# A change to a kernel

A Trainium2 kernel in raw Bass. Each change is traced through the code before it is run; then its result is given, and at the end why.

## The inputs

From the reference program:

~~~python
kernel_name = 'mk_lm_tower_d2_tok_ids256_r4_20ade0'
~~~

The reference program's inputs, by name, type and shape:

~~~text
x: int32 [2, 2048]
L0_tok_ple_table: float32 [32000, 512]
L0_attn_ln1_g: float32 [64]
L0_attn_ln1_b: float32 [64]
L0_attn_qkv_w: float32 [64, 192]
L0_attn_qkv_b: float32 [192]
L0_attn_bias_table: float32 [1023]
L0_attn_scale: float32 []
L0_attn_proj_w: float32 [64, 64]
L0_attn_proj_b: float32 [64]
L0_attn_ln2_g: float32 [64]
L0_attn_ln2_b: float32 [64]
L0_ffn_gate_w: float32 [64, 8]
L0_ffn_gate_b: float32 [8]
L0_ffn_w1: float32 [8, 64, 256]
L0_ffn_b1: float32 [8, 256]
L0_ffn_w2: float32 [8, 256, 64]
L0_ffn_b2: float32 [8, 64]
L1_attn_Wq: float32 [64, 64]
L1_attn_Wk: float32 [64, 64]
L1_attn_Wv: float32 [64, 64]
L1_attn_Wo: float32 [64, 64]
L1_ffn_Wq_pk: float32 [64, 512]
L1_ffn_pk_keys: float32 [2, 64, 8, 32]
L1_ffn_Wq: float32 [64, 512]
L1_ffn_keys_table: float32 [32768, 64]
L1_ffn_values_table: float32 [32768, 64]
L1_ffn_Wo: float32 [512, 64]
~~~

## The kernel

This version passes the check below. Parts that the changes do not touch are left out, as marked.

~~~python
from contextlib import ExitStack
import concourse.bass as bass
from concourse import mybir
ALU = mybir.AluOpType
ACT = mybir.ActivationFunctionType
AX = mybir.AxisListType
F32 = mybir.dt.float32
BF16 = mybir.dt.bfloat16
I32 = mybir.dt.int32
U32 = mybir.dt.uint32
U16 = mybir.dt.uint16
P = 128
D = 64
B, N = 2, 2048
TILES = B * N // P
BT = N // P
CH = 512
# ... lines 18 to 21 left out
E, F = 8, 256
CAP = 5 * B * N // (4 * E)
HEADS, NK, TOPK = 8, 64, 16
REACH = N - P
WIDE = REACH + N
# ... lines 27 to 32 left out
def bcast(ap, axis, shape):
    return ap.unsqueeze(axis).to_broadcast(shape)
class Link:
    def __init__(self, eng, sem):
        self.eng, self.sem, self.n = eng, sem, 0
    def __call__(self, ins):
        self.mark(ins)
        self.wait()
    def mark(self, ins):
        self.n += 1
        ins.then_inc(self.sem, 1)
    def wait(self):
        self.eng.wait_ge(self.sem, self.n)
    def restart(self):
        self.eng.wait_ge(self.sem, self.n)
        self.eng.sem_clear(self.sem)
        self.n = 0
def hold(eng, started, sem, value):
    value = eng.to_reg(value)
    eng.wait_ge(started, 1)
    eng.wait_ge(sem, value)
def layer_norm(nc, dve, link, src, dst, sq, st, s_var, s_std, n, affine=None):
    full = [P, TILES, D]
# ... lines 56 to 60 left out
    nc.vector.tensor_scalar(st[:, 1, :], st[:, 1, :], 1.0 / D, EPS, ALU.mult, ALU.add).then_inc(s_var, 1)
# ... lines 62 to 66 left out
        link(nc.vector.tensor_tensor(dst, dst, bcast(gain, 1, full), ALU.mult))
        link(nc.vector.tensor_tensor(dst, dst, bcast(shift, 1, full), ALU.add))
def root(nc, act, st, s_var, s_std, n):
    act.wait_ge(s_var, n)
    nc.scalar.activation(st[:, 2, :], st[:, 1, :], ACT.Sqrt).then_inc(s_std, 1)
def build(nc, A, out):
    with ExitStack() as whole:
        def sb(name, shape, dt=F32, ctx=whole):
            return ctx.enter_context(nc.sbuf_tensor(name, shape, dt))
        def ps(name, shape, dt=F32, ctx=whole):
            return ctx.enter_context(nc.psum_tensor(name, shape, dt))
        def sem(name, ctx=whole):
            return ctx.enter_context(nc.semaphore(name))
        h = sb("h", [P, TILES, D])
        xn = sb("xn", [P, TILES, D])
        xT = sb("xT", [P, TILES * P])
        st = sb("st", [P, 4, TILES])
        ident = sb("ident", [P, P])
        ident16 = sb("ident16", [P, P], BF16)
# ... lines 86 to 91 stand in the diff
                for g in range(TILES // 4):
                    if g >= 2:
                        pe.wait_ge(s_cp, g - 1)
                    for k in range(4):
                        last = nc.tensor.transpose(tp[g % 2][0:D, k * P:(k + 1) * P], xn[:, 4 * g + k, :], ident[:, :])
                    last.then_inc(s_tr, 1)
            def on_act():
                for g in range(TILES // 4):
                    act.wait_ge(s_tr, g + 1)
                    nc.scalar.activation(xT[0:D, g * CH:(g + 1) * CH], tp[g % 2][0:D, :], ACT.Copy).then_inc(s_cp, 1)
            return on_pe if phase == "pe" else on_act
        with ExitStack() as c:
            ids = sb("ids", [P, TILES], I32, c)
            idf = sb("idf", [P, TILES], F32, c)
# ... lines 106 to 117 stand in the diff
                dve.wait_ge(s_ids, 16)
                link(nc.vector.tensor_copy(idf[:, :], ids[:, :]))
                link(nc.vector.tensor_scalar(wrap[:, :], idf[:, :], 0.0, float(VOCAB), ALU.is_lt, ALU.mult))
                link(nc.vector.tensor_tensor(idf[:, :], idf[:, :], wrap[:, :], ALU.add))
                link(nc.vector.tensor_scalar(idf[:, :], idf[:, :], 0.0, float(VOCAB - 1), ALU.max, ALU.min))
# ... lines 123 to 129 stand in the diff
            def _(pool):
                nc.gpsimd.iota(rci[:, :], [[P, BT]], base=0, channel_multiplier=1).then_inc(s_iota, 1)
                nc.gpsimd.memset(ident[:, :], 0.0).then_inc(s_fill, 1)
                nc.gpsimd.memset(ident16[:, :], 0.0).then_inc(s_fill, 1)
                nc.gpsimd.memset(causal[:, :], 0.0).then_inc(s_fill, 1)
                pool.wait_ge(s_fill, 3)
                nc.gpsimd.affine_select(out=ident[:, :], in_=ident[:, :], compare_op=ALU.not_equal, fill=1.0,
                                        base=0, pattern=[[-1, P]], channel_multiplier=1)
                nc.gpsimd.affine_select(out=ident16[:, :], in_=ident16[:, :], compare_op=ALU.not_equal, fill=1.0,
                                        base=0, pattern=[[-1, P]], channel_multiplier=1)
                nc.gpsimd.affine_select(out=causal[:, :], in_=causal[:, :], compare_op=ALU.is_ge, fill=FAR,
                                        base=REACH, pattern=[[-1, WIDE]], channel_multiplier=1).then_inc(s_started, 1)
                pool.wait_ge(s_rows, 1)
                for t in range(TILES):
                    pool.indirect_dma_start(h[:, t, :], None, A["ple"],
                                            bass.IndirectOffsetOnAxis(ap=rows[:, t:t + 1], axis=0)).then_inc(s_tok, 16)
                pool.wait_ge(s_tok, 16 * TILES)
        def biased_attention(c, load, w0, wp, qkb, v_bias, proj_bias, table, scale, dest):
# ... lines 148 to 163 left out
            with ExitStack() as cc:
                s_w, s_qk, s_qkc, s_v, s_vc, s_pad = (sem("a0" + n, cc) for n in ("s_w", "s_qk", "s_qkc", "s_v", "s_vc", "s_pad"))
# ... lines 166 to 168 left out
                def _(sp):
                    for dst, src in load:
                        sp.dma_start(dst, src).then_inc(s_w, 16)
                    sp.wait_ge(s_w, 16 * nload)
                @block.tensor
                def _(pe):
                    pe.wait_ge(s_w, 16 * nload)
                    pe.wait_ge(s_pad, 1)
                    for g in range(TILES * P // CH):
                        if g >= 2:
                            pe.wait_ge(s_qkc, 2 * (g - 1))
                        nc.tensor.matmul(tp[g % 2][:, :], w0[:, 0:2 * D], xT[:, g * CH:(g + 1) * CH],
                                         start=True, stop=True).then_inc(s_qk, 1)
                    for g in range(TILES // 8):
                        for k in range(8):
                            last = nc.tensor.matmul(S[:, g * CH + k * D:g * CH + (k + 1) * D],
                                                    xT[:, (8 * g + k) * P:(8 * g + k + 1) * P], w0[:, 2 * D:3 * D],
                                                    start=True, stop=True)
                        last.then_inc(s_v, 1)
                @block.scalar
                def _(act):
                    for g in range(TILES * P // CH):
                        act.wait_ge(s_qk, g + 1)
                        for k, dst in ((0, qT), (1, kT)):
                            nc.scalar.activation(dst[0:D, g * CH:(g + 1) * CH], tp[g % 2][k * D:(k + 1) * D, :],
                                                 ACT.Identity, bias=qkb[:, k:k + 1]).then_inc(s_qkc, 1)
                @block.vector
                def _(dve):
                    nc.vector.memset(w0[D:P, :], 0.0).then_inc(s_pad, 1)
                    for pad in (kT, qs[0], qs[1]):
                        nc.vector.memset(pad[D:P, :], 0.0)
                    for g in range(TILES // 8):
                        dve.wait_ge(s_v, g + 1)
                        nc.vector.tensor_tensor(v[:, 8 * g:8 * g + 8, :], S[:, g * CH:(g + 1) * CH].rearrange("p (k d) -> p k d", d=D),
                                                bcast(v_bias, 1, [P, 8, D]), ALU.add).then_inc(s_vc, 1)
            names = "s_qs s_scores s_read s_max s_prob s_tp s_tpc s_o s_ob s_obt s_obs s_proj s_link s_done"
            (s_qs, s_scores, s_read, s_max, s_prob, s_tp, s_tpc, s_o, s_ob, s_obt, s_obs, s_proj, s_link,
             s_done) = (sem("a0" + n, c) for n in names.split())
# ... lines 207 to 223 left out
            def _(act):
                nc.scalar.preload_act_table(ACT.Exp)
                def stage(j, k):
                    nc.scalar.activation(qs[k][0:D, :], qT[:, bass.ds((2 * j + k) * P, P)], ACT.Copy).then_inc(s_qs, 1)
# ... lines 228 to 231 left out
                def turn_over(i):
                    act.wait_ge(s_obt, i + 1)
                    nc.scalar.activation(obT[:, :], OT, ACT.Copy).then_inc(s_obs, 1)
                def item(j, k, first, more):
# ... lines 236 to 240 left out
                    for q in range(NCH):
                        act.wait_ge(s_tp, NCH * i + q + 1)
                        nc.scalar.activation(probT[:, q * CH:(q + 1) * CH], tp[q % 2][:, :], ACT.Copy).then_inc(s_tpc, 1)
# ... lines 244 to 251 left out
            def _(pe):
# ... lines 253 to 260 left out
                def turn_over(i):
                    hold(pe, s_started, s_ob, i + 1)
                    nc.tensor.transpose(OT, ob[:, :], ident[:, :]).then_inc(s_obt, 1)
# ... lines 264 to 295 left out
            def _(dve):
# ... lines 297 to 323 left out
        def relu_attention(c, w3):
            TG = CH // P
            GROUPS = BT // TG
# ... lines 327 to 344 left out
            def _(sp):
                sp.dma_start(w3[0:D, :, :], A["L1_attn_wT"]).then_inc(s_w, 16)
            @block.gpsimd
            def _(pool):
                nc.gpsimd.memset(tri[:, :], 1.0).then_inc(s_fill, 1)
                pool.wait_ge(s_fill, 1)
                nc.gpsimd.affine_select(out=tri[:, :], in_=tri[:, :], compare_op=ALU.is_ge, fill=0.0,
                                        base=0, pattern=[[1, P]], channel_multiplier=-1).then_inc(s_tri, 1)
            @block.tensor
            def _(pe):
                def scores(b, g):
                    for m in range(TG * (g + 1)):
                        first = max(m - TG * g, 0) * P
# ... lines 358 to 396 left out
                with pe.Fori(0, B) as b:
                    for g in range(NCH):
                        nc.tensor.matmul(S[:, g * CH:(g + 1) * CH], w3[:, 0:2, :].rearrange("c a d -> c (a d)"),
                                         xT[:, bass.ds(b * N + g * CH, CH)], start=True, stop=True).then_inc(s_qk, 1)
# ... lines 401 to 415 left out
            def _(act):
                nc.scalar.preload_act_table(ACT.Relu)
                def turned(b, g):
                    act.wait_ge(s_obt, b * GROUPS + g + 1)
                    nc.scalar.activation(obT[:, :], OT[0:D, :], ACT.Copy).then_inc(s_obs, 1)
                with act.Fori(0, B) as b:
                    for g in range(NCH):
                        act.wait_ge(s_qk, b * NCH + g + 1)
                        for k, to in enumerate((qT, kT)):
                            nc.scalar.activation(to[0:D, g * CH:(g + 1) * CH], S[k * D:(k + 1) * D, g * CH:(g + 1) * CH],
                                                 ACT.Copy).then_inc(s_qkc, 1)
                    for g in range(GROUPS):
                        for m in range(TG * g):
                            act.wait_ge(s_scores, b * BLOCKS + below(g) + TG * g + m + 1)
                            nc.scalar.activation(probT[g % 2][:, m, :], S[:, m % NCH * CH:(m % NCH + 1) * CH],
                                                 ACT.Relu).then_inc(s_relu, 1)
# ... lines 432 to 436 left out
            def _(dve):
                nc.vector.memset(w3[D:P, :, :], 0.0).then_inc(s_pad, 1)
# ... lines 439 to 445 left out
                def divided(b, g):
                    dve.wait_ge(s_o, b * GROUPS + g + 1)
                    nc.vector.tensor_tensor(ob[:, :, :], O[:, 0:TG * D].rearrange("p (u d) -> p u d", d=D),
                                            bcast(rc[:, TG * g:TG * (g + 1)], 2, [P, TG, D]), ALU.mult).then_inc(s_ob, 1)
                def residual(b, g):
                    dve.wait_ge(s_proj, b * GROUPS + g + 1)
                    at = h[:, bass.ds(b * BT + TG * g, TG), :]
                    nc.vector.tensor_tensor(at, PR[:, 0:TG * D].rearrange("p (u d) -> p u d", d=D), at,
                                            ALU.add).then_inc(s_res, 1)
# ... lines 455 to 473 left out
        def norm_block(name, c, src, affines, dst=None, add_to=None, load=(), transpose=True):
            sq = sb(name + "sq", [P, TILES, D], F32, c)
            tp = [ps(f"{name}tp{k}", [P, CH], F32, c) for k in range(2)]
            s_w, s_var, s_std, s_norm, s_tr, s_cp, s_link = (sem(name + n, c) for n in (
                "s_w", "s_var", "s_std", "s_norm", "s_tr", "s_cp", "s_link"))
            block = c.enter_context(nc.Block())
            if load:
                @block.sync
                def _(sp):
                    for to, frm in load:
                        sp.dma_start(to, frm).then_inc(s_w, 16)
            @block.vector
            def _(dve):
                link = Link(dve, s_link)
                if load:
                    dve.wait_ge(s_w, 16 * len(load))
                at = src
                for n, affine in enumerate(affines):
                    layer_norm(nc, dve, link, at, xn[:, :, :], sq[:, :, :], st, s_var, s_std, n + 1, affine)
                    at = xn[:, :, :]
                if add_to is not None:
                    link(nc.vector.tensor_tensor(add_to, add_to, xn[:, :, :], ALU.add))
                nc.vector.memset(sq[:, 0, 0:1], 0.0).then_inc(s_norm, 1)
            @block.scalar
            def _(act):
                for n in range(len(affines)):
                    root(nc, act, st, s_var, s_std, n + 1)
                if transpose:
                    transposed("act", None, act, tp, s_norm, s_tr, s_cp)()
            if transpose:
                @block.tensor
                def _(pe):
                    transposed("pe", pe, None, tp, s_norm, s_tr, s_cp)()
        with ExitStack() as l0:
# ... lines 508 to 516 left out
            with ExitStack() as c:
                line = sb("line", [P, LX], F32, c)
                s_line, s_long, s_out, s_back, s_fill = (sem(n, c) for n in (
# ... lines 520 to 523 left out
                def _(sp):
                    sp.dma_start(line[:, 0:known], A["L0_attn_bias_table"].partition_broadcast(P)).then_inc(s_line, 16)
                    sp.wait_ge(s_long, 1)
                    sp.dma_start(shear.rearrange("(p n) -> p n", n=LX), line[:, :]).then_inc(s_out, 16)
                    sp.wait_ge(s_out, 16)
                    sp.dma_start(table[:, 0:1024], shear[0:P * (LX - 1)].rearrange("(p n) -> p n", n=LX - 1)[:, P - 1:P - 1 + 1024]
                                 ).then_inc(s_back, 16)
                @block.vector
                def _(dve):
                    dve.wait_ge(s_line, 16)
                    nc.vector.tensor_copy(line[:, known:LX], line[:, known - 1:known].to_broadcast([P, LX - known])).then_inc(s_long, 1)
                    dve.wait_ge(s_back, 16)
                    nc.vector.tensor_copy(table[:, 1024:WIDE], table[:, 1023:1024].to_broadcast([P, WIDE - 1024])).then_inc(s_fill, 1)
# ... lines 537 to 548 left out
            with ExitStack() as c:
                norm_block("n1", c, ao[:, :, :], [(vecs[:, 4, :], vecs[:, 5, :])], add_to=h[:, :, :], transpose=False)
        with ExitStack() as c:
            norm_block("n2", c, h[:, :, :], [None])
        with ExitStack() as moe:
            gw = sb("gw", [P, E], F32, moe)
            gb = sb("gb", [P, E], F32, moe)
            w1 = sb("w1", [P, E * F], F32, moe)
            w2 = sb("w2", [P, E, 2, D], F32, moe)
            b1 = sb("b1", [P, 2 * E], F32, moe)
            b2 = sb("b2", [P, E * D], F32, moe)
            rank = sb("rank", [P, E], F32, moe)
            ranki = sb("ranki", [P, E], I32, moe)
            upto = sb("upto", [P, P], F32, moe)
            ones = sb("ones", [P, P], F32, moe)
            lg = sb("lg", [P, TILES, E], F32, moe)
            pr = sb("pr", [P, TILES, E], F32, moe)
            one = sb("one", [P, TILES, E], F32, moe)
            run = [sb(f"run{k}", [P, TILES, E], F32, moe) for k in range(2)]
# ... lines 568 to 573 stand in the diff
                pc = ps("pc", [P, 2, TILES * E], F32, c)
                s_w, s_lg, s_sub, s_exp, s_one, s_cum, s_link, s_tri, s_rank, s_pad = (sem("m" + n, c) for n in (
                    "s_w", "s_lg", "s_sub", "s_exp", "s_one", "s_cum", "s_link", "s_tri", "s_rank", "s_pad"))
                block = c.enter_context(nc.Block())
                loads = [(gw[0:D, :], A["L0_ffn_gate_w"]), (gb[:, :], A["L0_ffn_gate_b"].partition_broadcast(P)),
                         (w1[0:D, :].rearrange("d (e f) -> d e f", e=E), A["L0_ffn_w1"].rearrange("e d f -> d e f")),
                         (w2[:, :, :, :].rearrange("p e a d -> p (e a) d"),
                          A["L0_ffn_w2"].rearrange("e (a p) d -> p (e a) d", p=P)),
                         (b1[:, :], A["b1_cols"]), (b2[:, :], A["L0_ffn_b2"].rearrange("e d -> (e d)").partition_broadcast(P))]
                @block.sync
                def _(sp):
                    for to, frm in loads:
                        sp.dma_start(to, frm).then_inc(s_w, 16)
# ... lines 587 to 593 stand in the diff
                    nc.gpsimd.affine_select(out=upto[:, :], in_=upto[:, :], compare_op=ALU.is_ge, fill=0.0,
                                            base=0, pattern=[[1, P]], channel_multiplier=-1).then_inc(s_tri, 1)
                @block.tensor
                def _(pe):
                    pe.wait_ge(s_w, 16 * len(loads))
                    pe.wait_ge(s_pad, 1)
                    for t in range(TILES):
                        last = nc.tensor.matmul(pl[:, t * E:(t + 1) * E], xT[:, t * P:(t + 1) * P], gw[:, :],
                                                start=True, stop=True)
                    last.then_inc(s_lg, 1)
                    pe.wait_ge(s_tri, 3)
                    pe.wait_ge(s_one, 1)
                    flat = one[:, :, :].rearrange("p t e -> p (t e)")
                    nc.tensor.matmul(pc[:, 0, :], upto[:, :], flat, start=True, stop=True)
                    nc.tensor.matmul(pc[:, 1, :], ones[:, :], flat, start=True, stop=True).then_inc(s_cum, 1)
                @block.scalar
                def _(act):
                    act.wait_ge(s_sub, 1)
                    nc.scalar.activation(pr[:, :, :], lg[:, :, :], ACT.Exp).then_inc(s_exp, 1)
                @block.vector
                def _(dve):
                    link = Link(dve, s_link)
# ... lines 616 to 621 stand in the diff
                    link(nc.vector.tensor_tensor(lg[:, :, :], pl[:, :].rearrange("p (t e) -> p t e", e=E),
                                                 bcast(gb[:, :], 1, full), ALU.add))
                    link(nc.vector.tensor_reduce(t0[:, :], lg[:, :, :], AX.X, ALU.max))
                    nc.vector.tensor_tensor(lg[:, :, :], lg[:, :, :], bcast(t0[:, :], 2, full), ALU.subtract).then_inc(s_sub, 1)
                    dve.wait_ge(s_exp, 1)
                    link(nc.vector.tensor_reduce(t1[:, :], pr[:, :, :], AX.X, ALU.add))
                    link(nc.vector.reciprocal(t1[:, :], t1[:, :]))
                    link(nc.vector.tensor_tensor(pr[:, :, :], pr[:, :, :], bcast(t1[:, :], 2, full), ALU.mult))
                    link(nc.vector.tensor_reduce(t0[:, :], pr[:, :, :], AX.X, ALU.max))
                    link(nc.vector.tensor_tensor(lg[:, :, :], pr[:, :, :], bcast(t0[:, :], 2, full), ALU.is_equal))
                    link(nc.vector.tensor_tensor(lg[:, :, :], lg[:, :, :], bcast(rank[:, :], 1, full), ALU.mult))
                    link(nc.vector.tensor_reduce(t1[:, :], lg[:, :, :], AX.X, ALU.max))
                    nc.vector.tensor_tensor(one[:, :, :], lg[:, :, :], bcast(t1[:, :], 2, full), ALU.is_equal).then_inc(s_one, 1)
                    dve.wait_ge(s_cum, 1)
                    link(nc.vector.tensor_copy(run[0][:, :, :], pc[:, 1, :].rearrange("p (t e) -> p t e", e=E)))
                    at, step = 0, 1
                    while step < TILES:
                        nc.vector.tensor_copy(run[1 - at][:, 0:step, :], run[at][:, 0:step, :])
                        link(nc.vector.tensor_tensor(run[1 - at][:, step:, :], run[at][:, step:, :],
                                                     run[at][:, 0:TILES - step, :], ALU.add))
                        at, step = 1 - at, 2 * step
                    link(nc.vector.tensor_tensor(gate[:, :, :], run[at][:, :, :],
# ... lines 644 to 724 stand in the diff
            w3 = sb("w3", [P, 4, D], F32, c)
            relu_attention(c, w3)
        with ExitStack() as c:
            norm_block("n4", c, h[:, :, :], [None])
        with ExitStack() as c:
            memory(nc, A, out, c, sb, ps, sem, h, xT, ident, ident16, causal, s_started)
def memory(nc, A, out, c, sb, ps, sem, h, xT, ident, ident16, causal, s_started):
    W = 2 * D
    RING = 4
    CREDIT = RING
    keys = sb("keys", [P, HEADS // 2, N], F32, c)
    vals = sb("vals", [P, BT, HEADS, D], F32, c)
    rowbuf = [sb(f"rowbuf{r}", [P, TOPK, W], F32, c) for r in range(RING)]
    prob = [sb(f"prob{k}", [P, N], F32, c) for k in range(2)]
    probT = sb("probT", [P, N], F32, c)
    wq = sb("wq", [D, HEADS * D], F32, c)
    wo = sb("wo", [P, 4, D], F32, c)
    msim = sb("msim", [D, HEADS * 2 * NK], F32, c)
# ... lines 743 to 775 left out
    with ExitStack() as cc:
# ... lines 777 to 779 left out
        s_w, s_m, s_mc, s_zero, s_iota = (sem("p" + n, cc) for n in ("s_w", "s_m", "s_mc", "s_zero", "s_iota"))
        block = cc.enter_context(nc.Block())
# ... lines 782 to 784 left out
        def _(sp):
            for to, frm in loads:
                sp.dma_start(to, frm).then_inc(s_w, 16)
        @block.tensor
        def _(pe):
            pe.wait_ge(s_w, 16 * len(loads))
            for m in range(HEADS * 2):
                last = nc.tensor.matmul(pm[:, m * NK:(m + 1) * NK], wd[:, m, :], kd[:, m, :], start=True, stop=True)
            last.then_inc(s_m, 1)
        @block.scalar
        def _(act):
            act.wait_ge(s_m, 1)
            for k in range(2):
                nc.scalar.activation(msim[:, k * CH:(k + 1) * CH], pm[:, k * CH:(k + 1) * CH], ACT.Copy).then_inc(s_mc, 1)
        @block.gpsimd
        def _(pool):
            nc.gpsimd.iota(headi[:, :, :], [[NK * NK, HEADS], [0, TOPK]], base=0, channel_multiplier=0).then_inc(s_iota, 1)
            nc.gpsimd.iota(placei[:, :], [[1, NC]], base=0, channel_multiplier=0).then_inc(s_iota, 1)
            nc.gpsimd.memset(vals[:, :, :, :], 0.0).then_inc(s_zero, 1)
        @block.vector
        def _(dve):
            dve.wait_ge(s_iota, 2)
            nc.vector.tensor_copy(headrow[:, :, :], headi[:, :, :])
            nc.vector.tensor_copy(place[:, :], placei[:, :])
            for few, at, n in FEW:
                nc.vector.tensor_copy(placefew[:, few:few + n], placei[:, at:at + n])
            nc.vector.memset(keys[:, :, :], 0.0)
            for k in range(2):
                nc.vector.memset(qs[k][(1 - k) * D:(2 - k) * D, :], 0.0)
# ... lines 814 to 818 left out
    s_xs, s_xsim, s_sim, s_top, s_q, s_qs, s_acc, s_kt, s_key, s_scores, s_max, s_prob, s_tp, s_tpc, s_o, s_rinv, s_ob = (
        sem("q" + n, c) for n in "s_xs s_xsim s_sim s_top s_q s_qs s_acc s_kt s_key s_scores s_max s_prob s_tp s_tpc s_o s_rinv s_ob".split())
    s_obt, s_obtc, s_pr, s_res, s_out, s_diff, s_wexp, s_row, s_scaled, s_link = (
        sem("q" + n, c) for n in "s_obt s_obtc s_pr s_res s_out s_diff s_wexp s_row s_scaled s_link".split())
    s_rows = [sem(f"s_rows{r}", c) for r in range(RING)]
# ... lines 824 to 829 left out
    block = c.enter_context(nc.Block())
# ... lines 831 to 839 left out
    def _(pool):
        def tile(j, k, first, more):
            t = 2 * j + k
            for hd in range(HEADS):
                if hd % HH == 0:
                    hold(pool, s_started, s_row, 2 * t + hd // HH + 1)
                hold(pool, s_started, s_acc, t * HEADS + hd + 1 - RING + CREDIT)
                for m in range(TOPK):
                    pool.indirect_dma_start(rowbuf[hd % RING][:, m, :], None, A["memory"],
                                            bass.IndirectOffsetOnAxis(ap=row[k][:, hd, m:m + 1], axis=0)
                                            ).then_inc(s_rows[hd % RING], 16)
        turns(pool, tile)
    @block.sync
    def _(sp):
        def tile(j, k, first, more):
            t = 2 * j + k
            sp.wait_ge(s_res, t + 1)
            sp.dma_start(out[bass.ds(t, 1), :, :].rearrange("a p d -> p (a d)"),
                         h[:, bass.ds(t, 1), :].rearrange("p a d -> p (a d)")).then_inc(s_out, 16)
        turns(sp, tile)
        sp.wait_ge(s_out, 16 * TILES)
    @block.scalar
    def _(act):
        nc.scalar.preload_act_table(ACT.Exp)
        def stage(t, k):
            nc.scalar.activation(xs[k][:, :], xT[0:D, bass.ds(t * P, P)], ACT.Copy).then_inc(s_xs, 1)
        def stage_ahead(t):
            nc.scalar.activation(xsim[:, :], xT[0:D, bass.ds(t * P, P)], ACT.Copy).then_inc(s_xsim, 1)
# ... lines 868 to 870 left out
        def scale_rows(t, k, hd):
            act.wait_ge(s_rows[hd % RING], 16 * TOPK * (t * (HEADS // RING) + hd // RING + 1))
# ... lines 873 to 880 left out
        def attend(n, hd):
            for q in range(NCH):
                act.wait_ge(s_tp, NCH * n + q + 1)
                nc.scalar.activation(probT[:, q * CH:(q + 1) * CH], tp[q % 2][:, :], ACT.Copy).then_inc(s_tpc, 1)
            act.wait_ge(s_rinv, n + 1)
            act.wait_ge(s_o, n + 1)
            nc.scalar.activation(ob[:, hd * D:(hd + 1) * D], O, ACT.Copy, scale=rinv[:, :]).then_inc(s_ob, 1)
        def output(t):
            act.wait_ge(s_obt, t + 1)
            nc.scalar.activation(obT[:, :], tp[0][:, :], ACT.Copy).then_inc(s_obtc, 1)
# ... lines 891 to 928 left out
    def _(pe):
# ... lines 930 to 996 left out
    def _(dve):
        link = Link(dve, s_link)
# ... lines 999 to 1018 left out
        def candidates():
# ... lines 1020 to 1022 left out
            at = 0
# ... lines 1024 to 1099 left out
        def output(t):
            dve.wait_ge(s_pr, t + 1)
            at = h[:, bass.ds(t, 1), :].rearrange("p a d -> p (a d)")
# ... lines 1103 to 1158 left out
~~~

## The check

Each version is built for the chip and then run in the instruction-level simulator with its race detector on. The run must end, and the outputs must be finite and agree with the reference within bounds. A version can fail by a data race, a semaphore race, a deadlock, NaN or inf, wrong values, a read of memory that it has not written, or a refusal by the build. The simulator fills memory that was never written with NaN and refuses most reads of bytes that still belong to an earlier tile.

## Change 1, to the kernel above

~~~diff
--- before.py
+++ after.py
@@ -86,6 +86,8 @@
         causal = sb("causal", [P, WIDE], BF16)
         rc = sb("rc", [P, BT])
         s_started = sem("s_started")
+        slots_in = nc.dram_tensor("slots_in", (E * CAP + B * N, D), F32, kind="Internal").ap()
+        slots_out = nc.dram_tensor("slots_out", (E * CAP, D), F32, kind="Internal").ap()
         def transposed(phase, pe, act, tp, s_norm, s_tr, s_cp):
             def on_pe():
                 pe.wait_ge(s_norm, 1)
@@ -106,12 +108,18 @@
             wrap = sb("wrap", [P, TILES], F32, c)
             rows = sb("rows", [P, TILES], U32, c)
             rci = sb("rci", [P, BT], I32, c)
-            s_ids, s_rows, s_link, s_tok, s_iota, s_fill = (sem(n, c) for n in (
-                "s_ids", "s_rows", "s_link0", "s_tok", "s_iota", "s_fill"))
+            s_ids, s_rows, s_link, s_tok, s_iota, s_fill, s_zero, s_clear = (sem(n, c) for n in (
+                "s_ids", "s_rows", "s_link0", "s_tok", "s_iota", "s_fill", "s_zero", "s_clear"))
             block = c.enter_context(nc.Block())
             @block.sync
             def _(sp):
                 sp.dma_start(ids[:, :], A["ids"]).then_inc(s_ids, 16)
+                sp.wait_ge(s_zero, 1)
+                part = E * CAP // 2
+                for k in range(2):
+                    sp.dma_start(slots_in[k * part:(k + 1) * part, :].rearrange("(p n) d -> p (n d)", p=P - D),
+                                 xT[D:P, 0:part * D // (P - D)]).then_inc(s_clear, 16)
+                sp.wait_ge(s_clear, 32)
             @block.vector
             def _(dve):
                 link = Link(dve, s_link)
@@ -123,7 +131,7 @@
                 nc.vector.tensor_scalar(rows[:, :], idf[:, :], float(PLE // D), float(PLE_START // D),
                                         ALU.mult, ALU.add).then_inc(s_rows, 1)
                 dve.wait_ge(s_iota, 1)
-                nc.vector.memset(xT[D:P, :], 0.0)
+                nc.vector.memset(xT[D:P, :], 0.0).then_inc(s_zero, 1)
                 link(nc.vector.tensor_scalar(rc[:, :], rci[:, :], 1.0, None, ALU.max))
                 link(nc.vector.reciprocal(rc[:, :], rc[:, :]))
             @block.gpsimd
@@ -568,6 +576,15 @@
             gate = sb("gate", [P, TILES, E], F32, moe)
             t0 = sb("t0", [P, TILES], F32, moe)
             t1 = sb("t1", [P, TILES], F32, moe)
+            keep = sb("keep", [P, TILES], F32, moe)
+            slot = sb("slot", [P, TILES], F32, moe)
+            put = sb("put", [P, TILES], U32, moe)
+            take = sb("take", [P, TILES], U32, moe)
+            weight = sb("weight", [P, TILES], F32, moe)
+            firsti = sb("firsti", [P, E], I32, moe)
+            first = sb("first", [P, E], F32, moe)
+            sparei = sb("sparei", [P, TILES], I32, moe)
+            spare = sb("spare", [P, TILES], F32, moe)
             full = [P, TILES, E]
             with ExitStack() as c:
                 pl = ps("pl", [P, TILES * E], F32, c)
@@ -587,7 +604,9 @@
                     sp.wait_ge(s_w, 16 * len(loads))
                 @block.gpsimd
                 def _(pool):
-                    nc.gpsimd.iota(ranki[:, :], [[-1, E]], base=E, channel_multiplier=0).then_inc(s_rank, 1)
+                    nc.gpsimd.iota(ranki[:, :], [[-1, E]], base=E, channel_multiplier=0)
+                    nc.gpsimd.iota(firsti[:, :], [[CAP, E]], base=-1, channel_multiplier=0)
+                    nc.gpsimd.iota(sparei[:, :], [[P, TILES]], base=E * CAP, channel_multiplier=1).then_inc(s_rank, 1)
                     nc.gpsimd.memset(upto[:, :], 1.0).then_inc(s_tri, 1)
                     nc.gpsimd.memset(ones[:, :], 1.0).then_inc(s_tri, 1)
                     pool.wait_ge(s_tri, 2)
@@ -616,6 +635,8 @@
                     nc.vector.memset(gw[D:P, :], 0.0).then_inc(s_pad, 1)
                     nc.vector.memset(w1[D:P, :], 0.0)
                     dve.wait_ge(s_rank, 1)
+                    nc.vector.tensor_copy(first[:, :], firsti[:, :])
+                    nc.vector.tensor_copy(spare[:, :], sparei[:, :])
                     link(nc.vector.tensor_copy(rank[:, :], ranki[:, :]))
                     dve.wait_ge(s_lg, 1)
                     dve.wait_ge(s_w, 16 * len(loads))
@@ -644,81 +665,128 @@
                                                  pc[:, 1, :].rearrange("p (t e) -> p t e", e=E), ALU.subtract))
                     link(nc.vector.tensor_tensor(gate[:, :, :], gate[:, :, :],
                                                  pc[:, 0, :].rearrange("p (t e) -> p t e", e=E), ALU.add))
-                    link(nc.vector.tensor_scalar(gate[:, :, :], gate[:, :, :], float(CAP), None, ALU.is_le))
                     link(nc.vector.tensor_tensor(gate[:, :, :], gate[:, :, :], one[:, :, :], ALU.mult))
-                    link(nc.vector.tensor_tensor(gate[:, :, :], gate[:, :, :], bcast(t0[:, :], 2, full), ALU.mult))
+                    link.mark(nc.vector.tensor_reduce(t1[:, :], gate[:, :, :], AX.X, ALU.add))
+                    link(nc.vector.tensor_tensor(lg[:, :, :], one[:, :, :], bcast(first[:, :], 1, full), ALU.mult))
+                    link.mark(nc.vector.tensor_scalar(keep[:, :], t1[:, :], float(CAP), None, ALU.is_le))
+                    link(nc.vector.tensor_reduce(slot[:, :], lg[:, :, :], AX.X, ALU.add))
+                    link.mark(nc.vector.tensor_tensor(weight[:, :], keep[:, :], t0[:, :], ALU.mult))
+                    link(nc.vector.tensor_tensor(slot[:, :], slot[:, :], t1[:, :], ALU.add))
+                    link(nc.vector.tensor_scalar(slot[:, :], slot[:, :], 0.0, float(E * CAP - 1), ALU.max, ALU.min))
+                    link.mark(nc.vector.tensor_tensor(take[:, :], slot[:, :], keep[:, :], ALU.mult))
+                    link(nc.vector.tensor_tensor(slot[:, :], slot[:, :], spare[:, :], ALU.subtract))
+                    link(nc.vector.tensor_tensor(slot[:, :], slot[:, :], keep[:, :], ALU.mult))
+                    link(nc.vector.tensor_tensor(put[:, :], slot[:, :], spare[:, :], ALU.add))
             with ExitStack() as c:
-                mid = [[sb(f"mid{k}{a}", [P, CH], F32, c) for a in range(2)] for k in range(2)]
+                RUN = CAP // P
+                REST = CAP - CH
+                xe = sb("xe", [P, E, RUN, D], F32, c)
+                xeT = sb("xeT", [P, E * CAP], F32, c)
+                mid = [sb(f"mid{k}", [P, 2, CAP], F32, c) for k in range(2)]
+                ye = sb("ye", [P, E, RUN, D], F32, c)
                 y = sb("y", [P, TILES, D], F32, c)
-                ye = [sb(f"ye{k}", [P, E, D], F32, c) for k in range(4)]
-                fine = sb("fine", [P, TILES * D], F32, c)
-                fini = sb("fini", [P, TILES * D], I32, c)
-                ph = [[ps(f"ph{k}{a}", [P, CH], F32, c) for a in range(2)] for k in range(2)]
-                py = ps("py", [P, 4, E * D], F32, c)
-                s_h, s_relu, s_y, s_taken, s_link, s_sum = (sem("x" + n, c) for n in (
-                    "s_h", "s_relu", "s_y", "s_taken", "s_link", "s_sum"))
+                CHUNK = 8
+                fine = sb("fine", [P, CHUNK * D], F32, c)
+                fini = sb("fini", [P, CHUNK * D], I32, c)
+                ph = [ps(f"ph{k}", [P, 3, CH], F32, c) for k in range(2)]
+                py = [ps(f"py{k}", [P, CH], F32, c) for k in range(2)]
+                s_pad, s_put, s_xe, s_turned, s_turnc, s_h, s_relu, s_y, s_ye, s_back, s_take, s_link, s_sum = (
+                    sem("x" + n, c) for n in ("s_pad s_put s_xe s_turned s_turnc s_h s_relu s_y s_ye s_back s_take "
+                                              "s_link s_sum").split())
                 block = c.enter_context(nc.Block())
-                GROUPS = TILES // 4
+                def part(k, a):
+                    return ph[k][:, a, :], ph[k][:, 2, a * REST:(a + 1) * REST]
+                @block.gpsimd
+                def _(pool):
+                    for t in range(TILES):
+                        pool.indirect_dma_start(slots_in, bass.IndirectOffsetOnAxis(ap=put[:, t:t + 1], axis=0),
+                                                xn[:, t, :], None).then_inc(s_put, 16)
+                    pool.wait_ge(s_back, 16 * E)
+                    for t in range(TILES):
+                        pool.indirect_dma_start(y[:, t, :], None, slots_out,
+                                                bass.IndirectOffsetOnAxis(ap=take[:, t:t + 1], axis=0)).then_inc(s_take, 16)
+                @block.sync
+                def _(sp):
+                    sp.wait_ge(s_put, 16 * TILES)
+                    for e in range(E):
+                        sp.dma_start(xe[:, e, :, :].rearrange("p k d -> p (k d)"),
+                                     slots_in[e * CAP:(e + 1) * CAP, :].rearrange("(p k) d -> p (k d)", p=P)).then_inc(s_xe, 16)
+                        sp.wait_ge(s_xe, 16 * (e + 1))
+                    for e in range(E):
+                        sp.wait_ge(s_ye, e + 1)
+                        sp.dma_start(slots_out[e * CAP:(e + 1) * CAP, :].rearrange("(p k) d -> p (k d)", p=P),
+                                     ye[:, e, :, :].rearrange("p k d -> p (k d)")).then_inc(s_back, 16)
+                    sp.wait_ge(s_back, 16 * E)
                 @block.tensor
                 def _(pe):
-                    with pe.Fori(0, GROUPS) as g:
-                        def widen(e):
+                    def turn(g):
+                        pe.wait_ge(s_xe, 16 * ((4 * g + 3) // RUN + 1))
+                        if g >= 2:
+                            pe.wait_ge(s_turnc, g - 1)
+                        for i in range(4 * g, 4 * g + 4):
+                            last = nc.tensor.transpose(py[g % 2][0:D, i % 4 * P:(i % 4 + 1) * P], xe[:, i // RUN, i % RUN, :],
+                                                       ident[:, :])
+                        last.then_inc(s_turned, 1)
+                    def widen(e):
+                        for a in range(2):
+                            for to, at, n in zip(part(e % 2, a), (0, CH), (CH, REST)):
+                                last = nc.tensor.matmul(to, w1[:, e * F + a * P:e * F + (a + 1) * P],
+                                                        xeT[:, e * CAP + at:e * CAP + at + n], start=True, stop=True)
+                        last.then_inc(s_h, 1)
+                    def narrow(e):
+                        pe.wait_ge(s_relu, e + 1)
+                        if e >= 2:
+                            pe.wait_ge(s_ye, e - 1)
+                        for k in range(RUN):
                             for a in range(2):
-                                last = nc.tensor.matmul(ph[e % 2][a][:, :], w1[:, e * F + a * P:e * F + (a + 1) * P],
-                                                        xT[:, bass.ds(g * CH, CH)], start=True, stop=True)
-                            last.then_inc(s_h, 1)
-                        def narrow(e):
-                            pe.wait_ge(s_relu, g * E + e + 1)
-                            if e == 0:
-                                pe.wait_ge(s_taken, 4 * g + 4)
-                            for t in range(4):
-                                for a in range(2):
-                                    last = nc.tensor.matmul(py[:, t, e * D:(e + 1) * D], mid[e % 2][a][:, t * P:(t + 1) * P],
-                                                            w2[:, e, a, :], start=(a == 0), stop=(a == 1))
-                            if e == E - 1:
-                                last.then_inc(s_y, 1)
-                        widen(0)
-                        for e in range(E):
-                            if e + 1 < E:
-                                widen(e + 1)
-                            narrow(e)
+                                last = nc.tensor.matmul(py[e % 2][:, k * D:(k + 1) * D], mid[e % 2][:, a, k * P:(k + 1) * P],
+                                                        w2[:, e, a, :], start=(a == 0), stop=(a == 1))
+                        last.then_inc(s_y, 1)
+                    for g in range(E * RUN // 4):
+                        turn(g)
+                    pe.wait_ge(s_turnc, E * RUN // 4)
+                    pe.wait_ge(s_pad, 1)
+                    widen(0)
+                    for e in range(E):
+                        if e + 1 < E:
+                            widen(e + 1)
+                        narrow(e)
                 @block.scalar
                 def _(act):
                     nc.scalar.preload_act_table(ACT.Relu)
-                    with act.Fori(0, GROUPS) as g:
-                        for e in range(E):
-                            act.wait_ge(s_h, g * E + e + 1)
-                            for a in range(2):
-                                last = nc.scalar.activation(mid[e % 2][a][:, :], ph[e % 2][a][:, :], ACT.Relu,
+                    for g in range(E * RUN // 4):
+                        act.wait_ge(s_turned, g + 1)
+                        nc.scalar.activation(xeT[0:D, g * CH:(g + 1) * CH], py[g % 2][0:D, :], ACT.Copy).then_inc(s_turnc, 1)
+                    for e in range(E):
+                        act.wait_ge(s_h, e + 1)
+                        for a in range(2):
+                            for frm, at, n in zip(part(e % 2, a), (0, CH), (CH, REST)):
+                                last = nc.scalar.activation(mid[e % 2][:, a, at:at + n], frm, ACT.Relu,
                                                             bias=b1[:, 2 * e + a:2 * e + a + 1])
-                            last.then_inc(s_relu, 1)
+                        last.then_inc(s_relu, 1)
                 @block.vector
                 def _(dve):
                     link = Link(dve, s_link)
-                    nc.vector.memset(fine[:, 0:1], 0.0).then_inc(s_taken, 4)
-                    with dve.Fori(0, GROUPS) as g:
-                        dve.wait_ge(s_y, g + 1)
-                        for t in range(4):
-                            nc.vector.tensor_tensor(ye[t][:, :, :], py[:, t, :].rearrange("p (e d) -> p e d", e=E),
-                                                    b2[:, :].rearrange("p (e d) -> p e d", e=E), ALU.add).then_inc(s_taken, 1)
-                        dve.wait_ge(s_taken, 4 * g + 8)
-                        for t in range(4):
-                            link.mark(nc.vector.tensor_tensor(ye[t][:, :, :], ye[t][:, :, :],
-                                                              gate[:, bass.ds(4 * g + t, 1), :].rearrange("p a e -> p (a e)")
-                                                              .unsqueeze(2).to_broadcast([P, E, D]), ALU.mult))
-                        link.wait()
-                        for t in range(4):
-                            link.mark(nc.vector.tensor_reduce(y[:, bass.ds(4 * g + t, 1), :].rearrange("p a d -> p (a d)"),
-                                                              ye[t][:, :, :].rearrange("p e d -> p d e"), AX.X, ALU.add))
-                        link.restart()
-                    yf = y[:, :, :].rearrange("p t d -> p (t d)")
-                    yc = xn[:, :, :].rearrange("p t d -> p (t d)")
-                    link(nc.vector.tensor_scalar(fini[:, :], yf, 0.0, 0.0, ALU.mult, ALU.is_equal))
-                    link(nc.vector.tensor_tensor(fine[:, :], yf, yf, ALU.is_equal))
-                    link(nc.vector.tensor_scalar(yc, yf, -1e4, 1e4, ALU.max, ALU.min))
-                    link(nc.vector.tensor_tensor(yc, yc, fine[:, :], ALU.mult))
-                    link(nc.vector.copy_predicated(yc, fini[:, :], yf))
-                    nc.vector.tensor_tensor(h[:, :, :], h[:, :, :], xn[:, :, :], ALU.add).then_inc(s_sum, 1)
+                    nc.vector.memset(xeT[D:P, :], 0.0).then_inc(s_pad, 1)
+                    for e in range(E):
+                        dve.wait_ge(s_y, e + 1)
+                        nc.vector.tensor_tensor(ye[:, e, :, :], py[e % 2][:, 0:RUN * D].rearrange("p (k d) -> p k d", d=D),
+                                                bcast(b2[:, e * D:(e + 1) * D], 1, [P, RUN, D]), ALU.add).then_inc(s_ye, 1)
+                    for n in range(TILES // CHUNK):
+                        ts = slice(n * CHUNK, (n + 1) * CHUNK)
+                        yf = y[:, ts, :].rearrange("p t d -> p (t d)")
+                        yc = xn[:, ts, :].rearrange("p t d -> p (t d)")
+                        hf = h[:, ts, :].rearrange("p t d -> p (t d)")
+                        if n == 0:
+                            dve.wait_ge(s_put, 16 * TILES)
+                        dve.wait_ge(s_take, 16 * CHUNK * (n + 1))
+                        link(nc.vector.tensor_tensor(y[:, ts, :], y[:, ts, :], bcast(weight[:, ts], 2, [P, CHUNK, D]), ALU.mult))
+                        link.mark(nc.vector.tensor_scalar(fini[:, :], yf, 0.0, 0.0, ALU.mult, ALU.is_equal))
+                        link.mark(nc.vector.tensor_tensor(fine[:, :], yf, yf, ALU.is_equal))
+                        link(nc.vector.tensor_scalar(yc, yf, -1e4, 1e4, ALU.max, ALU.min))
+                        link(nc.vector.tensor_tensor(yc, yc, fine[:, :], ALU.mult))
+                        link(nc.vector.copy_predicated(yc, fini[:, :], yf))
+                        link(nc.vector.tensor_tensor(hf, hf, yc, ALU.add))
         with ExitStack() as c:
             norm_block("n3", c, h[:, :, :], [None])
         with ExitStack() as c:
~~~

### Trace

1. The diff in order.
 - Adds DRAM `slots_in` (5120+4096 = 9216 rows) and `slots_out` (5120 rows), since CAP = 5·4096/32 = 640.
 - Start block: `s_zero`, `s_clear`, and two DMAs that clear `slots_in` from `xT[D:P]`.
 - Router tiles `keep, slot, put, take, weight, first, spare` and their int sources, two more iotas, two more copies.
 - Router arithmetic: the capacity mask and `gate` product become `slot`, `put`, `take` and `weight`.
 - Expert block rewritten: scatters (`s_put`), loads (`s_xe`), transposes through `py`, `widen` and `narrow` over `ph` and `py`, `ye` stores (`s_back`), gathers (`s_take`), a combine in four chunks.

2. Is the clear correct and ordered? `part` = 2560 rows. With 64 partitions that is 40 rows of 64, so 2560 elements each, and the source is `xT[D:P, 0:2560]`, which fits 4096 columns. The source memset now increments `s_zero`, on which sp waits. The DMAs cover rows 0..5119, and `sp.wait_ge(s_clear, 32)` waits for both in full before the block ends. The scatters come blocks later, so unused slots hold zeros.

3. Do the router inputs exist? The three iotas share one increment on the last. Each Q7 core runs its shares in order, and completion needs all eight cores, so the last completion covers the earlier ones. The copies of `first` and `spare` precede a linked copy on VectorE. The formula for `first` is 640e−1. `t1` is the one-based position: run minus the tile total plus the inclusive count through `upto`. Position 1 of expert 0 gives slot 0, and position 640 of expert 7 gives 4480−1+640 = 5119. Both are in range.

4. Are put and take legal? With keep = 1, `put` = (slot−spare)+spare = slot. With keep = 0 it is spare = 5120+128t+p, at most 9215, and unique. `take` is 0 for a dropped token, whose weight is also 0, and row 0 of `slots_out` is finite. All integers stay far below 2^24. One in-place pair deserves a check: `link.mark(... take ...)` reads `slot`, and the next instruction writes `slot` without a wait. This is a write after a read on one engine; the Trainium skill page on VectorE describes the pipeline flush before the next op, calls it no data-visibility fence, and measures only read-after-write. The later instruction itself reads the `slot` that it overwrites. Elsewhere `mark` is followed by a linked instruction whose wait covers both before a dependent read: `keep`, then the slot reduction, then `weight`. That holds.

5. Banks: each `ph` is three 2 KiB banks, twice; each `py` is one, twice: eight in all, where the removed code also used 4+4. Parts: a=0 uses bank 0 plus columns 0:128 of bank 2; a=1 uses bank 1 plus 128:256 of bank 2. Each is a single start/stop matmul, so cleared written-bits lose no sum. `narrow` closes a=0, a=1 for each k before the next k starts.

6. SBUF growth: old block 8+8+8+8+8 = 40 KiB; new block 10+20+10+10+8+2+2 = 62 KiB. Adding roughly 41 KiB of whole-kernel tiles and about 22 KiB of expert tiles leaves it near 125 KiB, far below 208.

7. Turn phase. g=0 waits `s_xe` ≥ 16, g=1 waits 32 (7//5+1 = 2), g=9 waits 128 (39//5+1 = 8). Could another load's increments meet 16? Sp issues load e+1 only after `sp.wait_ge(s_xe, 16 * (e + 1))`, so each threshold has one set of increments. Bank reuse: g=2 needs `s_turnc` ≥ 1, the copy of g=0; g=9 needs 8, the copy of g=7. Columns e·640+k·128+p hold slot 5p+k, and the `ye` store uses the same "(p k)" order. `xeT[D:P]` is zeroed under `s_pad`.

8. Expert phase. For e=0: widen(0), widen(1), then `narrow(0)` waits `s_relu` 1 and writes `py[0]` after all ten turn copies. widen(2) rewrites `ph[0]` after that same wait. ScalarE rewrites `mid[0]` after `s_h` ≥ 3, which follows narrow(0) on the PE, where matmuls complete in order. narrow(2) waits `s_ye` ≥ 1; narrow(7) waits 6, which is expert 5 in `py[1]`. No cycle: sp reaches its `s_ye` loop after the loads and needs nothing later. The WAR and bank questions close here.

9. DRAM flow. Sp waits `s_put` ≥ 512, the full total of 32 scatters, before its first load. Pool waits `s_back` ≥ 128, the full total, before its first gather. VectorE overwrites `xn` only after `s_put` 512. The scatters are unordered among themselves, but step 4 made their rows distinct.

10. Gather side. Pool runs `for t in range(TILES)` with `.then_inc(s_take, 16)` and has no wait between gathers. All 32 may be in flight on one semaphore. VectorE waits at `16 * CHUNK * (n + 1)`: 128 for n=0, 256, 384, then 512. Is 128 a promise about gathers 0..7? The Trainium skill's DMA page says that a DMA's sixteen engines finish independently, and that with two DMAs in flight on one semaphore a lower threshold can pass before the earlier one has landed. Gather 7 may stand at 15 engines while gather 8 supplies one, and the wait for 128 passes. `y[:, 7, :]` is then read, and written in place, while the gather may still write it.

11. Does any line close that? The sp loads have a wait per load, and the start gathers use only the full 16·32; `s_rows` in `memory` is one semaphore per ring slot, its refill held by `s_acc`. The `s_take` loop has neither a wait per gather nor one semaphore per chunk. Waiting on `s_back` precedes all gathers and orders none of them. Only n=3 waits for the total. Being on one queue does not help, since the skill denies completion order there.

12. Weighing. Arithmetic, capacity layout, PSUM reuse, SBUF space and the DRAM hand-overs hold in the printed lines. The remaining fault is the partial waits at 128, 256 and 384 on a semaphore with later gathers already in flight: different increments can meet them. The associated access to `y` would be a data race as well, but the ambiguous wait comes first. The forecast is a semaphore race, with a pass possible should the detector regard gathers of one software queue as finishing in order.

Verdict before the run: it fails with a semaphore race (chance of passing: 30 in 100).

### Result

The version failed with a semaphore race.

~~~text
SemaphoreRace: DVE (I-2087) waits for semaphore $175 xs_take >= 128, which can be met by Pool (I-1685) (incremented it to 16), Pool (I-1688) (incremented it to 32), Pool (I-1691) (incremented it to 48), Pool (I-1694) (incremented it to 64), Pool (I-1697) (incremented it to 80), Pool (I-1700) (incremented it to 96), Pool (I-1703) (incremented it to 112), Pool (I-1706) (incremented it to 128) and also by Pool (I-1727) (incremented it to 240), Pool (I-1730) (incremented it to 256), Pool (I-1733) (incremented it to 272), Pool (I-1736) (incremented it to 288), Pool (I-1739) (incremented it to 304), Pool (I-1742) (incremented it to 320), Pool (I-1745) (incremented it to 336), Pool (I-1748) (incremented it to 352): on hardware the wait may pass after either.
~~~

## Trying a fix

Step 10 found it: xs_take >= 128 is VectorE's wait at n=0. Pool's increments to 16 through 128 are gathers 0 to 7; 240 through 352 are gathers 14 to 21. A repair must give each chunk its own full count.

~~~diff
--- before.py
+++ after.py
@@ -691,7 +691,8 @@
                 ph = [ps(f"ph{k}", [P, 3, CH], F32, c) for k in range(2)]
                 py = [ps(f"py{k}", [P, CH], F32, c) for k in range(2)]
-                s_pad, s_put, s_xe, s_turned, s_turnc, s_h, s_relu, s_y, s_ye, s_back, s_take, s_link, s_sum = (
-                    sem("x" + n, c) for n in ("s_pad s_put s_xe s_turned s_turnc s_h s_relu s_y s_ye s_back s_take "
+                s_pad, s_put, s_xe, s_turned, s_turnc, s_h, s_relu, s_y, s_ye, s_back, s_link, s_sum = (
+                    sem("x" + n, c) for n in ("s_pad s_put s_xe s_turned s_turnc s_h s_relu s_y s_ye s_back "
                                               "s_link s_sum").split())
+                s_take = [sem(f"xs_take{n}", c) for n in range(TILES // CHUNK)]
                 block = c.enter_context(nc.Block())
                 def part(k, a):
@@ -705,5 +706,5 @@
                     for t in range(TILES):
                         pool.indirect_dma_start(y[:, t, :], None, slots_out,
-                                                bass.IndirectOffsetOnAxis(ap=take[:, t:t + 1], axis=0)).then_inc(s_take, 16)
+                                                bass.IndirectOffsetOnAxis(ap=take[:, t:t + 1], axis=0)).then_inc(s_take[t // CHUNK], 16)
                 @block.sync
                 def _(sp):
@@ -780,5 +781,5 @@
                         if n == 0:
                             dve.wait_ge(s_put, 16 * TILES)
-                        dve.wait_ge(s_take, 16 * CHUNK * (n + 1))
+                        dve.wait_ge(s_take[n], 16 * CHUNK)
                         link(nc.vector.tensor_tensor(y[:, ts, :], y[:, ts, :], bcast(weight[:, ts], 2, [P, CHUNK, D]), ALU.mult))
                         link.mark(nc.vector.tensor_scalar(fini[:, :], yf, 0.0, 0.0, ALU.mult, ALU.is_equal))
~~~

Each of four semaphores receives eight gathers of 16, and its wait asks for all 128, so no other gather can meet it. The waits together still cover all 32 gathers. Three more semaphores are held in this block, and SBUF and PSUM are unchanged. The remaining risk is a second fault in the combine or in the left-out lines after it, hidden so far; the printed links and totals show none. Chance of passing: 88 in 100.

The patched version passed the check.

The run passed under the detector, not on a chip, and shows no second fault behind the first. The patch cures the fault: each wait asks for the total of the eight gathers on its semaphore. Its cost is three more semaphores. VectorE may still start a chunk while Pool's later gathers are in flight, and no wait is added between gathers. The "must" before the patch is too strict: with the one semaphore, Pool could wait for each eight gathers before it issues the next eight, or VectorE could wait for all 512 before its first chunk. The printed code shows no other partial wait to mend.

## Why change 1 failed

The deciding rule is on the Trainium skill's DMA page: a DMA's engines finish independently, so a threshold below the total of the DMAs in flight on one semaphore does not say which of them landed.

Before the change no DMA filled `y`: VectorE wrote it itself with `tensor_reduce`, and its `link` waits came before the reads.

The failing version can give wrong values on a chip. The skill page reports stale data observed on trn2 when two DMAs in flight share a semaphore. Here VectorE could scale `y` rows that have not arrived, or a late gather could overwrite rows already scaled. How often that would happen was not measured.

The trace in hindsight. The forecast was right. Step 10 decided it, by setting the four thresholds beside a gather loop without waits; step 11 then searched for a closing line and found none. Step 10 took the next gather as its example, while the message names later ones; the missing wait is the same. The result settles the doubt left in step 12, whether the detector would take gathers of one software queue as finishing in order: the check does not assume it. The patched version keeps the slot arithmetic, PSUM reuse and DRAM hand-overs that steps 2 to 9 examined.

To carry over. When a change lets a consumer start on chunks of a stream of DMAs, compare each wait with the sum of all increments that the DMAs issued by then may make on that semaphore. A threshold below that sum identifies no chunk unless every increment that the wait does not count is ordered after the wait or after the increments that it counts. A semaphore per chunk makes each threshold the full sum.
